# Chunked attention with decay, then an expert-choice top-k feed-forward layer

A Trainium2 kernel in raw Bass, and a series of changes to it. Each change is traced through the code, then its result is given.

The kernel runs in three stages, whose buffers are opened by `c1`, `c2` and `c3`, and within a stage the order between engines is set by hand-placed semaphores. In the second stage TensorE, ScalarE and VectorE walk eight batches in two groups of four heads, sharing eight PSUM banks for projections, transposes, scores and outputs. Within its attention steps VectorE also runs one `find` round per batch, eight rounds in all, each of which takes the eight largest entries of `left` and blanks them with `match_replace`. All of this selection work counts on one semaphore, `topk`, and after the last round `tokens_of_slots` completes `top` and builds `top_t` and `tok_spread`; TensorE transposes `top` and `top_t` into `bank[0]`. The third stage gathers the chosen tokens with one-hot matmuls, runs the experts and scatters the gated results back.

## The inputs

The reference program's inputs, by name, type and shape:

~~~text
L0_attn_x: float32 [8, 256, 128]
L0_attn_Wq: float32 [1024, 128]
L0_attn_Wk: float32 [1024, 128]
L0_attn_Wv: float32 [1024, 128]
L0_attn_Wg: float32 [8, 128]
L0_attn_bg: float32 [8]
L0_attn_Wo: float32 [128, 1024]
L0_attn_qk_gain: float32 []
L0_ffn_gate_w: float32 [128, 8]
L0_ffn_w1: float32 [8, 128, 512]
L0_ffn_w2: float32 [8, 512, 128]
~~~

## The kernel

This version passes the check below. Parts that the changes do not touch are left out, as marked.

~~~python
import math
import concourse.bass as bass
from concourse import mybir
from contextlib import ExitStack
def norm_attention_and_expert_choice_ffn_kernel(
    nc: bass.Bass,
    x: bass.AP,
    Wq: bass.AP,
    Wk: bass.AP,
    Wv: bass.AP,
    Wg: bass.AP,
    bg: bass.AP,
    Wo: bass.AP,
    qk_gain: bass.AP,
    gate_w: bass.AP,
    w1: bass.AP,
    w2: bass.AP,
    out: bass.AP,
):
    fp32 = mybir.dt.float32
    fp32r = mybir.dt.float32r
    fp16 = mybir.dt.float16
# ... lines 23 to 25 left out
    ALU = mybir.AluOpType
    ACT = mybir.ActivationFunctionType
    AX = mybir.AxisListType
    ds = bass.ds
    P = 128
    B, T, D = x.shape
    HT = T // P
    NT = B * HT
    H = Wg.shape[0]
    C = 64
    G = 4
    GW = G * P
    E = gate_w.shape[1]
    F = w1.shape[2]
    FT = F // P
    K = 2 * T // E
    BP = B * K // P
    TOPS = 8
    LN_EPS, RMS_EPS = 1e-5, 1e-6
    NEG = -1.0e30
    UNIT = 2.0 * P
    assert D == P and HT == 2 and T == 4 * C and H == 2 * G and 2 * K == P and B * E == 64 and E == H
    def bc(ap, *shape):
        return ap.broadcast_to(list(shape))
    ctx = ExitStack()
    with ctx:
        def sb(name, shape, dt=fp32):
            return ctx.enter_context(nc.sbuf_tensor(name, shape, dt))
        def sem(name):
            return ctx.enter_context(nc.semaphore(name))
        def sems(name, n):
            return [sem(f"{name}{i}") for i in range(n)]
        bank = [ctx.enter_context(nc.psum_tensor(f"bank{i}", [P, 512], fp32)) for i in range(8)]
# ... lines 59 to 76 left out
        xT_all = front.enter_context(nc.sbuf_tensor("xT_all", [P, B, 2, T], fp32r))
        proj_w = front.enter_context(nc.sbuf_tensor("proj_w", [P, 3, 2, H * P], fp32r))
        left = front.enter_context(nc.sbuf_tensor("left", [B * E, T], fp32))
        emask = front.enter_context(nc.sbuf_tensor("emask", [B * E, E], fp32))
        with ExitStack() as c1:
            def sb1(name, shape, dt=fp32):
                return c1.enter_context(nc.sbuf_tensor(name, shape, dt))
            def sem1(name):
                return c1.enter_context(nc.semaphore(name))
# ... lines 86 to 125 left out
            DVE_TILES = 11
# ... lines 127 to 138 left out
            steps += ["q0", "q1", "k0", "k1", "xTh0", "xTl0", "xTh1", "xTl1", "xTh2", "xTl2", "xTh3", "xTl3"]
            steps += ["z", "zn", "za", "gmax", "gsh", "logg", "gsum", "ginv", "probs", "n0", "n1", "decay", "left"]
            for n, name in enumerate(steps):
                dve_at[name] = n + 1
            @block.sync
            def _(sp):
                x_v = x.rearrange("b (h p) d -> p (b h) d", p=P)
                for m in range(4):
                    sp.dma_start(x_in[:, 4 * m:4 * m + 4, :], x_v[:, 4 * m:4 * m + 4, :]).then_inc(load_x[m], 16)
                sp.dma_start(wq_in[:, :, :], Wq.rearrange("(h p) d -> p h d", p=P)).then_inc(load_q, 16)
                sp.dma_start(wk_in[:, :, :], Wk.rearrange("(h p) d -> p h d", p=P)).then_inc(load_k, 16)
                sp.dma_start(wo_in[:, :], Wo).then_inc(load_o, 16)
                sp.dma_start(wv_in[:, :, :], Wv.rearrange("(h p) d -> p h d", p=P)).then_inc(load_v, 16)
                for loaded in (*load_x, load_q, load_k, load_o, load_v):
                    sp.wait_ge(loaded, 16)
                sp.wait_ge(load_s, 64)
# ... lines 155 to 157 left out
                def done(ins):
                    nonlocal n
                    n += 1
                    ins.then_inc(made, 1)
                    pool.wait_ge(made, n)
# ... lines 163 to 191 left out
                def done(name, ins):
                    nonlocal n
                    n += 1
                    assert act_at[name] == n, name
                    ins.then_inc(a, 1)
# ... lines 197 to 200 left out
                def weight_hi(w, j):
                    name = f"{'qk'[w]}{j}"
                    act.wait_ge(pe_s, pe_at[name])
                    done(name, act.activation(proj_w[:, w, 0, j * GW:(j + 1) * GW], bank[2 + 2 * w + j][:, :], ACT.Copy))
# ... lines 205 to 234 left out
            def _(pe):
                n = 0
                def done(name, ins):
                    nonlocal n
                    n += 1
                    assert pe_at[name] == n, name
                    ins.then_inc(pe_s, 1)
# ... lines 242 to 282 left out
                BH = B * H
                pe.matmul(bank[5][:, 0:BH], later[:, :], by_tile[:, 0], start=True, stop=True)
                pe.matmul(bank[5][:, BH:2 * BH], later[:, :], by_tile[:, 0], start=True, stop=False)
                done("decay", pe.matmul(bank[5][:, BH:2 * BH], whole[:, :], by_tile[:, 1], start=False, stop=True))
                pe.wait_ge(d, dve_at["probs"])
                for t in range(HT):
# ... lines 289 to 292 left out
            def _(dve):
                n = 0
                def done(name, ins):
                    nonlocal n
                    n += 1
                    assert dve_at[name] == n, (name, n)
                    ins.then_inc(d, 1)
                def after(name):
                    dve.wait_ge(d, dve_at[name])
# ... lines 302 to 346 left out
                    src = xT[:, m * 512:(m + 1) * 512].rearrange("p (b t) -> p b t", b=2)
                    hi, lo = xT_all[:, 2 * m:2 * m + 2, 0, :], xT_all[:, 2 * m:2 * m + 2, 1, :]
                    done(f"xTh{m}", dve.tensor_copy(hi, src))
                    after(f"xTh{m}")
                    done(f"xTl{m}", dve.tensor_tensor(lo, src, hi.bitcast(fp32), ALU.subtract))
                dve.wait_ge(pe_s, pe_at["logits"])
                lg = bank[2][:, 0:NT * (H + E)].rearrange("p (t c) -> p t c", t=NT)
                done("z", dve.tensor_tensor(z[:, :, :], lg[:, :, 0:H], bc(bg_in[:, :].unsqueeze(1), P, NT, H), ALU.add))
                after("z")
                done("zn", dve.tensor_scalar(zn[:, :, :], z[:, :, :], -1.0, 0.0, ALU.mult, ALU.max))
                after("zn")
                done("za", dve.scalar_tensor_tensor(out=za[:, :, :], in0=zn[:, :, :], scalar=2.0, in1=z[:, :, :],
                                                    op0=ALU.mult, op1=ALU.add))
                done("gmax", dve.tensor_reduce(gmax[:, :], lg[:, :, H:H + E], AX.X, ALU.max))
                after("gmax")
                done("gsh", dve.tensor_tensor(gsh[:, :, :], lg[:, :, H:H + E], bc(gmax[:, :].unsqueeze(2), P, NT, E),
                                              ALU.subtract))
                dve.wait_ge(a, act_at["zln"])
                done("logg", dve.tensor_tensor(logg[:, :, :], za[:, :, :], zn[:, :, :], ALU.add))
                dve.wait_ge(a, act_at["gexp"])
                done("gsum", dve.reduce_sum(gsum[:, :], gsh[:, :, :], AX.X))
                after("gsum")
                done("ginv", dve.reciprocal(ginv[:, :], gsum[:, :]))
                after("ginv")
                done("probs", dve.tensor_tensor(
                    probs[:, :, :, :].rearrange("p h b e -> p b h e"),
                    gsh[:, :, :].rearrange("p (b h) e -> p b h e", h=HT),
                    bc(ginv[:, :].rearrange("p (b h) -> p b h", h=HT).unsqueeze(3), P, B, HT, E), ALU.mult))
                for j in range(2):
                    dve.wait_ge(a, act_at[f"n{j}"])
                    cols = slice(j * GW, (j + 1) * GW)
                    done(f"n{j}", dve.tensor_tensor(proj_w[:, 2, 1, cols], bank[3 + j][:, :],
                                                    proj_w[:, 2, 0, cols].bitcast(fp32), ALU.subtract))
                dve.wait_ge(a, act_at["decay3"])
                flat = decay[:, :, :, :].rearrange("p b h k -> p (b h k)")
                done("decay", dve.tensor_scalar(flat, flat, cross_c[:, 0:1], None, ALU.mult))
                dve.wait_ge(pe_s, pe_at["probsT"])
                done("left", dve.tensor_copy(left[:, :], bank[6][0:B * E, 0:T]))
                assert n == len(steps)
        NB = 4
        FIND = 8
        with ExitStack() as c2:
            def sb2(name, shape, dt=fp32):
                return c2.enter_context(nc.sbuf_tensor(name, shape, dt))
            def sem2(name):
                return c2.enter_context(nc.semaphore(name))
            def sems2(name, n):
                return [sem2(f"{name}{i}") for i in range(n)]
            xs = sb2("xs", [P, 2, T], fp32r)
            top = sb2("top", [B * E, 2, K])
            top_i = sb2("top_i", [B * E, K], u32)
            best = sb2("best", [B * E, TOPS])
            best_i = sb2("best_i", [B * E, TOPS], u32)
            held = sb2("held", [B * E, 2])
            left_next = sb2("left_next", [B * E, T])
            top_t = sb2("top_t", [B * E, 2, K])
            qk = [sb2(f"qk{i}", [P, NB, GW]) for i in range(2)]
            junk = sb2("junk", [P, NB, G, P])
            ssq = [sb2(f"ssq{i}", [P, NB * G]) for i in range(2)]
            ms = sb2("ms", [P, NB * G])
            eps_c = sb2("eps_c", [P, NB * G])
            three_c = sb2("three_c", [P, NB * G])
            lms = sb2("lms", [P, NB * G])
            r0 = sb2("r0", [P, NB * G])
            nt = sb2("nt", [P, NB * G])
            vS = [sb2(f"vS{i}", [P, HT, GW]) for i in range(2)]
            qT = sb2("qT", [P, 2, G, T], fp16)
            kT = sb2("kT", [P, 2, G, T], fp16)
            sc = sb2("sc", [P, G * HT, C])
            ex = sb2("ex", [P, G * HT, C])
            smax = sb2("smax", [P, G * HT])
            ssum = sb2("ssum", [P, G * HT])
            sinv = sb2("sinv", [P, G * HT])
            AT = sb2("AT", [P, G, 3, P])
            s_zero = sem2("s_zero")
            xs_loaded = sem2("xs_loaded")
            experts_s = sem2("experts_loaded")
            pj = sems2("projected", 6)
            sq = sems2("squared", NB)
            raw = sems2("raw_copied", NB)
            vcp = sems2("v_copied", 2)
            mean = sems2("mean_sq", 2)
            lnm = sems2("ln_mean", 2)
            rsq = sems2("rsqrt", 2)
            newt = sem2("newton")
            nrm = sems2("normalised", 2)
            tr = sems2("transposed", NB)
            hi_s = sems2("hi_copied", NB)
            lo_s = sems2("lo_copied", NB)
            cross_s = sems2("cross_scores", 2)
            diag_s = sem2("chunk_scores")
            masked = sem2("masked")
            maxed = sem2("maxed")
            shifted = sem2("shifted")
# ... lines 441 to 448 left out
            summed_out = sem2("residual_added")
            topk = sem2("topk")
            slots = sem2("slots_turned")
            PJB = [bank[0], bank[1], bank[6]]
            TRB = [bank[2], bank[3]]
            DB, XB, OB = bank[4], bank[5], bank[7]
            block = c2.enter_context(nc.Block())
            @block.sync
            def _(sp):
                src = xT_all[:, :, :, :].bitcast(fp32).rearrange("p b c t -> p b (c t)")
                dst = xs[:, :, :].bitcast(fp32).rearrange("p c t -> p (c t)")
                sp.dma_start(dst, src[:, 2, :]).then_inc(xs_loaded, 16)
                sp.dma_start(w1_in[:, :, :], w1.rearrange("e d f -> d e f")).then_inc(experts_s, 16)
                sp.dma_start(w2_in[:, :, :], w2.rearrange("e (f p) d -> p (e f) d", p=P)).then_inc(experts_s, 16)
                with sp.Fori(3, B) as b:
                    sp.wait_ge(pj[5], 2 * b)
                    sp.dma_start(dst, src[:, ds(b, 1), :].rearrange("p o t -> p (o t)")).then_inc(xs_loaded, 16)
                sp.wait_ge(xs_loaded, 16 * (B - 2))
                sp.wait_ge(experts_s, 32)
            @block.tensor
            def _(pe):
                def project(b, g, k, fresh=False):
                    u = 2 * b + g
                    if isinstance(b, int) and b < 2:
# ... lines 473 to 484 left out
                    mm.then_inc(pj[k], 1)
                def turn(b, g, k, fresh=False):
                    u = 2 * b + g
                    pe.wait_ge(nrm[k // 2], u + 1)
                    if k >= 2:
                        pe.wait_ge(lo_s[k - 2], u + 1)
                    elif not fresh:
                        pe.wait_ge(lo_s[k + 2], u)
                    for h in range(G):
                        mm = pe.transpose(TRB[k % 2][:, h * P:(h + 1) * P], qk[g][:, k, h * P:(h + 1) * P], ident[:, :])
                    mm.then_inc(tr[k], 1)
                PARTS = ((1, 0), (0, 1), (0, 0))
                def cross(b, g, n, fresh=False):
                    u = 2 * b + g
                    if n == 0:
# ... lines 500 to 512 left out
                    mm.then_inc(cross_s[n], 1)
                def chunk(b, g, fresh=False):
                    if not fresh:
                        pe.wait_ge(at_s, 2 * b + g)
                    for h in range(G):
                        for t in range(HT):
                            for c in range(2):
                                o = t * P + c * C
                                for m, (a_, b_) in enumerate(PARTS):
                                    mm = pe.matmul(DB[c * C:(c + 1) * C, (h * HT + t) * C:(h * HT + t + 1) * C],
                                                   qT[:, a_, h, o:o + C], kT[:, b_, h, o:o + C],
                                                   start=(m == 0), stop=(m == 2))
                    mm.then_inc(diag_s, 1)
                def turn_attn(b, g):
                    pe.wait_ge(attn_s, 2 * b + g + 1)
                    for h in range(G):
                        mm = pe.transpose(DB[:, h * P:(h + 1) * P], ex[:, h * HT:(h + 1) * HT, :].rearrange("p t s -> p (t s)"),
                                          ident[:, :])
                    mm.then_inc(ta, 1)
                def values(b, g, h, fresh=False):
                    u = 2 * b + g
                    if h == 0:
# ... lines 535 to 540 left out
                        mm = pe.matmul(OB[:, dst * D:(dst + 1) * D], AT[:, h, blk, :],
                                       vS[g][:, src, h * P:(h + 1) * P], start=(g == 0 and h == 0 and n == 0),
                                       stop=(g == 1 and h == G - 1 and n > 0), skip_group_check=True)
                    if h == G - 1:
                        mm.then_inc(av, 1)
                def step(b, g, first=False, last=False, fresh1=False):
                    nb, ng = (b, 1) if g == 0 else (b + 1, 0)
                    pb, pg = (b, 0) if g == 1 else (b - 1, 1)
                    turn(b, g, 0, first)
                    if not last:
                        project(nb, ng, 0)
                    turn(b, g, 1, first)
                    if not last:
                        project(nb, ng, 1)
                    turn(b, g, 2)
                    if not last:
                        project(nb, ng, 2)
                    if not first:
                        turn_attn(pb, pg)
                    turn(b, g, 3)
                    if not last:
                        project(nb, ng, 3)
                        project(nb, ng, 4)
                    if not first:
                        for h in range(G):
                            values(pb, pg, h, fresh1)
                    if not last:
                        project(nb, ng, 5)
                    cross(b, g, 0, first)
                    chunk(b, g, first)
                    cross(b, g, 1)
                for k in range(6):
                    project(0, 0, k, fresh=True)
                step(0, 0, first=True)
                step(0, 1, fresh1=True)
                step(1, 0)
                with pe.Fori(1, B - 1) as j:
                    step(j, 1)
                    step(j + 1, 0)
                step(B - 1, 1, last=True)
                pe.wait_ge(topk, FIND * (K // TOPS) + 2)
                pe.transpose(bank[0][:, 0:B * E], top[:, :, :].rearrange("p a k -> p (a k)"), ident[0:B * E, 0:B * E])
                pe.transpose(bank[0][:, 64:64 + B * E], top_t[:, :, :].rearrange("p a k -> p (a k)"),
                             ident[0:B * E, 0:B * E]).then_inc(slots, 1)
                turn_attn(B - 1, 1)
                for h in range(G):
                    values(B - 1, 1, h)
            @block.scalar
            def _(act):
                def square(b, g, k, fresh=False):
                    u = 2 * b + g
                    act.wait_ge(pj[k], u + 1)
                    if not fresh:
                        act.wait_ge(sq[k], u)
                        act.wait_ge(nrm[k // 2], u - 1)
                    for h in range(G):
                        ins = act.activation(junk[:, k, h, :], PJB[k % 3][:, h * P:(h + 1) * P], ACT.Square,
                                             accum_out=ssq[g][:, k * G + h:k * G + h + 1])
                    ins.then_inc(sq[k], 1)
                def rsqrt(b, g, t):
                    u = 2 * b + g
                    cols = slice(t * 2 * G, (t + 1) * 2 * G)
                    act.wait_ge(mean[t], u + 1)
                    act.activation(lms[:, cols], ms[:, cols], ACT.Ln, scale=1.0 / P).then_inc(lnm[t], 1)
                    act.wait_ge(lnm[t], u + 1)
                    act.activation(r0[:, cols], lms[:, cols], ACT.Exp, scale=-0.5).then_inc(rsq[t], 1)
                def hi(b, g, k):
                    dst = (qT, kT)[k % 2][:, 0, :, (k // 2) * P:(k // 2 + 1) * P]
                    act.wait_ge(tr[k], 2 * b + g + 1)
                    act.activation(dst, TRB[k % 2][:, :].rearrange("p (h t) -> p h t", h=G), ACT.Copy)\
                       .then_inc(hi_s[k], 1)
                def value(b, g, t, fresh=False):
                    u = 2 * b + g
                    act.wait_ge(pj[NB + t], u + 1)
                    if not fresh:
                        act.wait_ge(av, u - 1)
                    act.activation(vS[g][:, t, :], PJB[1 + t][:, :], ACT.Copy).then_inc(vcp[t], 1)
                def exps(b, g):
                    act.wait_ge(shifted, 2 * b + g + 1)
                    act.activation(ex[:, :, :], sc[:, :, :], ACT.Exp).then_inc(exped, 1)
                def attn_T(b, g):
                    act.wait_ge(ta, 2 * b + g + 1)
                    for t in range(HT):
                        for c in range(2):
                            rows = slice(c * C, (c + 1) * C)
                            ins = act.activation(AT[rows, :, t, rows],
                                                 DB[t * C:(t + 1) * C, :].rearrange("p (h c) -> p h c", h=G)[:, :, rows],
                                                 ACT.Copy)
                    ins.then_inc(at_s, 1)
                def step(b, g, first=False, last=False, fresh=False):
                    nb, ng = (b, 1) if g == 0 else (b + 1, 0)
                    pb, pg = (b, 0) if g == 1 else (b - 1, 1)
                    hi(b, g, 0)
                    if not first:
                        exps(pb, pg)
                    if not last:
                        square(nb, ng, 0, fresh)
                    hi(b, g, 1)
                    if not last:
                        square(nb, ng, 1, fresh)
                        rsqrt(nb, ng, 0)
                    if not first:
                        attn_T(pb, pg)
                    hi(b, g, 2)
                    hi(b, g, 3)
                    if not last:
                        square(nb, ng, 2, fresh)
                        square(nb, ng, 3, fresh)
                        value(nb, ng, 0, fresh)
                        rsqrt(nb, ng, 1)
                        value(nb, ng, 1, fresh)
# ... lines 652 to 662 left out
                with act.Fori(1, B - 1) as j:
                    step(j, 1)
                    step(j + 1, 0)
                step(B - 1, 1, last=True)
                exps(B - 1, 1)
                attn_T(B - 1, 1)
# ... lines 669 to 699 left out
            def _(dve):
                def raw_copy(b, g, k):
                    dve.wait_ge(sq[k], 2 * b + g + 1)
                    dve.tensor_copy(qk[g][:, k, :], PJB[k % 3][:, :]).then_inc(raw[k], 1)
                def lo(b, g, k):
                    cols = slice((k // 2) * P, (k // 2 + 1) * P)
                    w = (qT, kT)[k % 2]
                    dve.wait_ge(hi_s[k], 2 * b + g + 1)
                    dve.tensor_tensor(w[:, 1, :, cols], TRB[k % 2][:, :].rearrange("p (h t) -> p h t", h=G),
                                      w[:, 0, :, cols], ALU.subtract).then_inc(lo_s[k], 1)
                def softmax_shift(b, g):
                    u = 2 * b + g
                    dve.wait_ge(diag_s, u + 1)
                    dve.scalar_tensor_tensor(out=sc[:, :, :], in0=DB[:, :].rearrange("p (h s) -> p h s", s=C),
                                             scalar=score_c[:, 0:1], in1=bc(causal[:, :].unsqueeze(1), P, G * HT, C),
                                             op0=ALU.mult, op1=ALU.add).then_inc(masked, 1)
                    dve.wait_ge(masked, u + 1)
                    dve.tensor_reduce(smax[:, :], sc[:, :, :], AX.X, ALU.max).then_inc(maxed, 1)
                    dve.wait_ge(maxed, u + 1)
                    dve.tensor_tensor(sc[:, :, :], sc[:, :, :], bc(smax[:, :].unsqueeze(2), P, G * HT, C),
                                      ALU.subtract).then_inc(shifted, 1)
                def softmax_norm(b, g):
                    u = 2 * b + g
                    dve.wait_ge(exped, u + 1)
                    dve.reduce_sum(ssum[:, :], ex[:, :, :], AX.X).then_inc(summed, 1)
                    dve.wait_ge(summed, u + 1)
                    dve.reciprocal(sinv[:, :], ssum[:, :]).then_inc(inverted, 1)
                    dve.wait_ge(inverted, u + 1)
                    dve.tensor_tensor(ex[:, :, :], ex[:, :, :], bc(sinv[:, :].unsqueeze(2), P, G * HT, C), ALU.mult)\
                       .then_inc(attn_s, 1)
                def cross_weights(b, g, n):
                    dve.wait_ge(cross_s[n], 2 * b + g + 1)
                    src = XB[:, :].rearrange("p (h t) -> p h t", h=2)
                    heads = slice(2 * n, 2 * n + 2)
                    ends = XB[0:C, :].rearrange("p (h k t) -> p h k t", h=2, t=C)[:, :, 0:4:3, :]
                    dve.tensor_scalar(AT[0:C, heads, 0:2, C:P], ends, cross_c[0:C, 0:1], None, ALU.mult)
                    w = decay[:, ds(b, 1), g * G + 2 * n:g * G + 2 * n + 2, :].rearrange("p o h k -> p (o h) k")
                    dve.tensor_tensor(AT[:, heads, 2, :].rearrange("p h (k t) -> p h k t", k=2),
                                      src[:, :, C:3 * C].rearrange("p h (k t) -> p h k t", k=2),
                                      bc(w.unsqueeze(3), P, 2, 2, C), ALU.mult).then_inc(crossed[n], 1)
                def residual(b):
                    dve.wait_ge(av, 2 * b + 2)
                    rows = x_in[:, ds(HT * b, HT), :].rearrange("p h d -> p (h d)")
                    dve.tensor_tensor(rows, rows, OB[:, 0:T], ALU.add).then_inc(summed_out, 1)
                def find(r):
                    if not isinstance(r, int) or r:
                        dve.wait_ge(topk, FIND * r - 3)
                        dve.tensor_copy(top[:, 0, ds((r - 1) * TOPS, TOPS)], best[:, :]).then_inc(topk, 1)
                        dve.tensor_copy(top_i[:, ds((r - 1) * TOPS, TOPS)], best_i[:, :]).then_inc(topk, 1)
                        dve.tensor_copy(left[:, :], left_next[:, :]).then_inc(topk, 1)
                        dve.wait_ge(topk, FIND * r)
                    dve.tensor_copy(held[:, 0:1], left[:, 0:1]).then_inc(topk, 1)
                    dve.max(best[:, :], left[:, :]).then_inc(topk, 1)
                    dve.wait_ge(topk, FIND * r + 2)
                    dve.tensor_copy(held[:, 1:2], best[:, 0:1]).then_inc(topk, 1)
                    dve.max_index(best_i[:, :], best[:, :], left[:, :]).then_inc(topk, 1)
                    dve.match_replace(left_next[:, :], best[:, :], left[:, :], -1.0).then_inc(topk, 1)
                def tokens_of_slots():
                    done = FIND * (K // TOPS)
                    dve.wait_ge(topk, done - 3)
                    dve.tensor_copy(top[:, 0, (K // TOPS - 1) * TOPS:], best[:, :]).then_inc(topk, 1)
                    dve.tensor_copy(top_i[:, (K // TOPS - 1) * TOPS:], best_i[:, :]).then_inc(topk, 1)
                    dve.wait_ge(topk, done - 1)
                    dve.tensor_copy(top[:, 1, :], top[:, 0, :]).then_inc(topk, 1)
                    dve.tensor_copy(top_t[:, 0, :], top_i[:, :]).then_inc(topk, 1)
                    dve.tensor_copy(top_t[:, 1, :], top_i[:, :]).then_inc(topk, 1)
                    dve.wait_ge(topk, done + 2)
                    dve.tensor_tensor(
                        tok_spread[:, :].rearrange("p (e k) -> p e k", e=E), bc(top_t[:, 0, :].unsqueeze(1), B * E, E, K),
                        bc(emask[:, :].unsqueeze(2), B * E, E, K), ALU.mult).then_inc(topk, 1)
                def slot_rows():
                    dve.wait_ge(slots, 1)
                    for dst, at in ((slot_gate, 0), (slot_tok, 64)):
                        for odd in range(2):
                            rows = slice(odd * K, (odd + 1) * K)
                            src = bank[0][rows, at:at + B * E].rearrange("p (bp o e) -> p o e bp", o=2, e=E)[:, odd]
                            dve.tensor_scalar(dst[rows, :, :], src, float(T * odd * (at > 0)), None, ALU.add)
                def step(b, g, first=False, last=False):
                    nb, ng = (b, 1) if g == 0 else (b + 1, 0)
                    pb, pg = (b, 0) if g == 1 else (b - 1, 1)
                    if not first:
                        softmax_shift(pb, pg)
                    lo(b, g, 0)
                    if not first:
                        softmax_norm(pb, pg)
                    lo(b, g, 1)
                    if not last:
                        raw_copy(nb, ng, 0)
                    if not last:
                        raw_copy(nb, ng, 1)
                    if not first:
                        cross_weights(pb, pg, 1)
                    lo(b, g, 2)
                    lo(b, g, 3)
                    if not last:
                        raw_copy(nb, ng, 2)
                        raw_copy(nb, ng, 3)
                    if g == 1:
                        find(b)
                    if g == 0 and not first:
                        residual(pb)
                    if last:
                        tokens_of_slots()
                    cross_weights(b, g, 0)
                dve.wait_ge(s_zero, 4)
                for k in range(NB):
                    raw_copy(0, 0, k)
# ... lines 807 to 809 left out
                with dve.Fori(1, B - 1) as j:
                    step(j, 1)
                    step(j + 1, 0)
                step(B - 1, 1, last=True)
                softmax_shift(B - 1, 1)
                cross_weights(B - 1, 1, 1)
# ... lines 816 to 819 left out
        with ExitStack() as c3:
            def sb3(name, shape, dt=fp32):
                return c3.enter_context(nc.sbuf_tensor(name, shape, dt))
            def sem3(name):
                return c3.enter_context(nc.semaphore(name))
            def sems3(name, n):
                return [sem3(f"{name}{i}") for i in range(n)]
            NSLOT = B * K
# ... lines 828 to 856 left out
            ACC = bank[0:4]
            UPB = [bank[4], bank[5]]
            YB = [bank[6], bank[7]]
# ... lines 860 to 862 left out
            def _(sp):
                for m in range(4):
                    sp.wait_ge(res_s, m + 1)
                    sp.dma_start(out_v[:, 4 * m:4 * m + 4, :], x_in[:, 4 * m:4 * m + 4, :]).then_inc(out_s, 16)
                sp.wait_ge(out_s, 64)
            @block.tensor
            def _(pe):
                def ask(j, k, first=False):
                    if not first:
                        pe.wait_ge(spread, 2 * j + k - 1)
                    pe.matmul(bank[k][:, :], pick_b[:, ds(2 * j + k, 1), :].rearrange("p o t -> p (o t)"),
                              tok_spread[:, :], start=True, stop=True).then_inc(asked, 1)
                def gather(j, k, first=False):
                    b = 2 * j + k
                    pe.wait_ge(hot, b + 1)
                    if not first:
                        pe.wait_ge(gath_l, b - 1)
                    for n, (rows, t) in enumerate(((xn_l, 0), (xn_l, 1), (xn_h, 0), (xn_h, 1))):
                        mm = pe.matmul(bank[2 + k][:, :], rows[:, ds(HT * b + t, 1), :].rearrange("p o d -> p (o d)"),
                                       onehot[k][:, t, :], start=(n == 0), stop=(n == 3))
                    mm.then_inc(gath, 1)
# ... lines 884 to 895 left out
                def ups(e, par, j):
                    pe.wait_ge(w1l_s[par], j + 1)
                    for f in range(FT):
                        if f >= 2:
                            pe.wait_ge(gelu[f - 2], e + 1)
                        elif not isinstance(e, int) or e:
                            pe.wait_ge(gelu[f + 2], e)
                        for n, (a_, b_) in enumerate(((1, 0), (0, 1), (0, 0))):
                            mm = pe.matmul(UPB[f % 2][:, :], w1_hl[par][:, a_, f * P:(f + 1) * P],
                                           picked[:, b_, ds(e, 1), :].rearrange("p o s -> p (o s)"),
                                           start=(n == 0), stop=(n == 2))
                        mm.then_inc(up[f], 1)
                def downs(e, par, j):
                    pe.wait_ge(gelu[FT - 1], e + 1)
                    if not isinstance(e, int) or e >= 2:
                        pe.wait_ge(gated, e - 1)
                    for s in range(BP):
                        for f in range(FT):
                            mm = pe.matmul(YB[par][:, s * D:(s + 1) * D], hid[par][:, f, s * P:(s + 1) * P],
                                           w2_in[:, ds(FT * e + f, 1), :].rearrange("p o d -> p (o d)"), start=(f == 0), stop=(f == FT - 1))
                    mm.then_inc(down, 1)
                def scatter(e, par, first=False):
                    pe.wait_ge(y_lo, e + 1)
                    pe.wait_ge(back_s, BP * e + BP)
                    for s in range(BP):
                        for n in (1, 0):
                            mm = pe.matmul(ACC[s][:, :], y_hl[par][:, n, s, :], back[par][:, s, :],
                                           start=(first and n == 1), stop=True, skip_group_check=True)
                    mm.then_inc(scat, 1)
# ... lines 925 to 950 left out
            def _(act):
                def copy_tokens(j, k, first=False):
                    act.wait_ge(asked, 2 * j + k + 1)
                    if not first:
                        act.wait_ge(hot, 2 * j + k - 1)
                    act.activation(tok_bc[k][:, :], bank[k][:, :], ACT.Copy).then_inc(spread, 1)
                def gathered_hi(j, k):
                    b = 2 * j + k
                    act.wait_ge(gath, b + 1)
                    act.activation(picked[:, 0, :, ds(K * b, K)], bank[2 + k][:, :].rearrange("p (e s) -> p e s", e=E),
                                   ACT.Copy).then_inc(gath_h, 1)
                for k in range(2):
# ... lines 963 to 967 left out
                for k in range(2):
                    gathered_hi(B // 2 - 1, k)
                def gelus(j, first=False):
                    for par in range(2):
                        e = 2 * j + par
                        for f in range(FT):
                            act.wait_ge(up[f], e + 1)
                            if f == 0 and not first:
                                act.wait_ge(down, e - 1)
                            act.activation(hid[par][:, f, :], UPB[f % 2][:, :], ACT.Gelu_apprx_tanh)\
                               .then_inc(gelu[f], 1)
# ... lines 979 to 985 left out
            def _(pool):
                for e in range(2):
                    pool.tensor_copy(w1_hl[e][:, 0, :], w1_in[:, e, :]).then_inc(w1h_s[e], 1)
                    pool.wait_ge(w1h_s[e], 1)
                    pool.tensor_tensor(w1_hl[e][:, 1, :], w1_in[:, e, :], w1_hl[e][:, 0, :].bitcast(fp32),
                                       ALU.subtract).then_inc(w1l_s[e], 1)
            @block.vector
            def _(dve):
                def split_w1(par, j):
                    dve.wait_ge(up[FT - 1], 2 * j + par - 1)
                    src = w1_in[:, ds(2 * j + par, 1), :].rearrange("p o f -> p (o f)")
                    dve.tensor_copy(w1_hl[par][:, 0, :], src).then_inc(w1h_s[par], 1)
                    dve.wait_ge(w1h_s[par], j + 1)
                    dve.tensor_tensor(w1_hl[par][:, 1, :], src, w1_hl[par][:, 0, :].bitcast(fp32),
                                      ALU.subtract).then_inc(w1l_s[par], 1)
                def onehots(j, k, first=False):
                    b = 2 * j + k
                    dve.wait_ge(spread, b + 1)
                    if not first:
                        dve.wait_ge(gath, b - 1)
                    for t in range(HT):
                        ins = dve.tensor_scalar(onehot[k][:, t, :], tok_bc[k][:, :], tok_col[:, t:t + 1], None,
                                                ALU.is_equal)
                    ins.then_inc(hot, 1)
                def gathered_lo(j, k):
                    b = 2 * j + k
                    dve.wait_ge(gath_h, b + 1)
                    dve.tensor_tensor(picked[:, 1, :, ds(K * b, K)],
                                      bank[2 + k][:, :].rearrange("p (e s) -> p e s", e=E),
                                      picked[:, 0, :, ds(K * b, K)].bitcast(fp32), ALU.subtract).then_inc(gath_l, 1)
                for k in range(2):
                    onehots(0, k, first=True)
# ... lines 1018 to 1021 left out
                for k in range(2):
                    gathered_lo(B // 2 - 1, k)
                def expert(e, par, j, peel=False, last=False):
                    for s in range(BP):
                        if s == 0 and not peel:
                            dve.wait_ge(scat, e - 1)
                        dve.tensor_scalar(back[par][:, s, :], tok_row[:, :],
                                          slot_tok[:, ds(e, 1), s:s + 1].rearrange("p o k -> p (o k)"), None,
                                          ALU.is_equal).then_inc(back_s, 1)
                    if not last:
                        split_w1(par, j + 1)
                    dve.wait_ge(down, e + 1)
                    dve.tensor_tensor(y[par][:, :, :], YB[par][:, :].rearrange("p (s d) -> p s d", s=BP),
                                      bc(slot_gate[:, ds(e, 1), :].rearrange("p o s -> p (o s)").unsqueeze(2), P, BP, D),
                                      ALU.mult).then_inc(gated, 1)
                    dve.wait_ge(gated, e + 1)
# ... lines 1038 to 1046 left out
                for par in range(2):
                    expert(E - 2 + par, par, E // 2 - 1, last=True)
                for m in range(4):
                    dve.wait_ge(moe_t, m + 1)
# ... lines 1051 to 1053 left out
_INS = ['L0_attn_x', 'L0_attn_Wq', 'L0_attn_Wk', 'L0_attn_Wv', 'L0_attn_Wg', 'L0_attn_bg', 'L0_attn_Wo',
        'L0_attn_qk_gain', 'L0_ffn_gate_w', 'L0_ffn_w1', 'L0_ffn_w2']
_OUTS = [((8, 256, 128), 'float32')]
def kernel(**inputs):
# ... lines 1058 to 1060 left out
    from concourse.bass_utils import run_bass_kernel_spmd as _run
    nc = _bacc.Bacc("TRN2", target_bir_lowering=False, num_devices=1)
    arrays, args = {}, []
    for name in _INS:
# ... lines 1065 to 1068 left out
        args.append(nc.dram_tensor(f"in_{name}_dram", a.shape, _mybir.dt.from_np(a.dtype), kind="ExternalInput").ap())
    for i, (shape, dtype) in enumerate(_OUTS):
        dt = _mybir.dt.from_np(_np.dtype(dtype))
        args.append(nc.dram_tensor(f"out_{i}_dram", shape, dt, kind="ExternalOutput").ap())
# ... lines 1073 to 1077 left out
~~~

## The check

Each version is built for the chip and then run in the instruction-level simulator with its race detector on. The run must end, and the outputs must be finite and agree with the reference within bounds. A version can fail by a data race (a PSUM bank conflict among them), a semaphore race, a deadlock, NaN or inf, wrong values, a read of memory that it has not written, or a refusal by the build. The simulator fills memory that was never written with NaN and refuses most reads of bytes that still belong to an earlier tile.

## Change 1, to the kernel above

~~~diff
--- before.py
+++ after.py
@@ -384,7 +384,7 @@
                 done("left", dve.tensor_copy(left[:, :], bank[6][0:B * E, 0:T]))
                 assert n == len(steps)
         NB = 4
-        FIND = 8
+        FIND = 6
         with ExitStack() as c2:
             def sb2(name, shape, dt=fp32):
                 return c2.enter_context(nc.sbuf_tensor(name, shape, dt))
@@ -397,7 +397,6 @@
             top_i = sb2("top_i", [B * E, K], u32)
             best = sb2("best", [B * E, TOPS])
             best_i = sb2("best_i", [B * E, TOPS], u32)
-            held = sb2("held", [B * E, 2])
             left_next = sb2("left_next", [B * E, T])
             top_t = sb2("top_t", [B * E, 2, K])
             qk = [sb2(f"qk{i}", [P, NB, GW]) for i in range(2)]
@@ -578,7 +577,7 @@
                     step(j, 1)
                     step(j + 1, 0)
                 step(B - 1, 1, last=True)
-                pe.wait_ge(topk, FIND * (K // TOPS) + 2)
+                pe.wait_ge(topk, FIND * (K // TOPS) + 3)
                 pe.transpose(bank[0][:, 0:B * E], top[:, :, :].rearrange("p a k -> p (a k)"), ident[0:B * E, 0:B * E])
                 pe.transpose(bank[0][:, 64:64 + B * E], top_t[:, :, :].rearrange("p a k -> p (a k)"),
                              ident[0:B * E, 0:B * E]).then_inc(slots, 1)
@@ -742,28 +741,24 @@
                     rows = x_in[:, ds(HT * b, HT), :].rearrange("p h d -> p (h d)")
                     dve.tensor_tensor(rows, rows, OB[:, 0:T], ALU.add).then_inc(summed_out, 1)
                 def find(r):
+                    n = FIND * r
                     if not isinstance(r, int) or r:
-                        dve.wait_ge(topk, FIND * r - 3)
-                        dve.tensor_copy(top[:, 0, ds((r - 1) * TOPS, TOPS)], best[:, :]).then_inc(topk, 1)
-                        dve.tensor_copy(top_i[:, ds((r - 1) * TOPS, TOPS)], best_i[:, :]).then_inc(topk, 1)
-                        dve.tensor_copy(left[:, :], left_next[:, :]).then_inc(topk, 1)
-                        dve.wait_ge(topk, FIND * r)
-                    dve.tensor_copy(held[:, 0:1], left[:, 0:1]).then_inc(topk, 1)
+                        dve.wait_ge(topk, n)
                     dve.max(best[:, :], left[:, :]).then_inc(topk, 1)
-                    dve.wait_ge(topk, FIND * r + 2)
-                    dve.tensor_copy(held[:, 1:2], best[:, 0:1]).then_inc(topk, 1)
+                    dve.wait_ge(topk, n + 1)
                     dve.max_index(best_i[:, :], best[:, :], left[:, :]).then_inc(topk, 1)
                     dve.match_replace(left_next[:, :], best[:, :], left[:, :], -1.0).then_inc(topk, 1)
+                    dve.tensor_copy(top[:, 0, ds(r * TOPS, TOPS)], best[:, :]).then_inc(topk, 1)
+                    dve.wait_ge(topk, n + 3)
+                    dve.tensor_copy(top_i[:, ds(r * TOPS, TOPS)], best_i[:, :]).then_inc(topk, 1)
+                    dve.tensor_copy(left[:, :], left_next[:, :]).then_inc(topk, 1)
                 def tokens_of_slots():
                     done = FIND * (K // TOPS)
-                    dve.wait_ge(topk, done - 3)
-                    dve.tensor_copy(top[:, 0, (K // TOPS - 1) * TOPS:], best[:, :]).then_inc(topk, 1)
-                    dve.tensor_copy(top_i[:, (K // TOPS - 1) * TOPS:], best_i[:, :]).then_inc(topk, 1)
-                    dve.wait_ge(topk, done - 1)
+                    dve.wait_ge(topk, done)
                     dve.tensor_copy(top[:, 1, :], top[:, 0, :]).then_inc(topk, 1)
                     dve.tensor_copy(top_t[:, 0, :], top_i[:, :]).then_inc(topk, 1)
                     dve.tensor_copy(top_t[:, 1, :], top_i[:, :]).then_inc(topk, 1)
-                    dve.wait_ge(topk, done + 2)
+                    dve.wait_ge(topk, done + 3)
                     dve.tensor_tensor(
                         tok_spread[:, :].rearrange("p (e k) -> p e k", e=E), bc(top_t[:, 0, :].unsqueeze(1), B * E, E, K),
                         bc(emask[:, :].unsqueeze(2), B * E, E, K), ALU.mult).then_inc(topk, 1)
~~~

The change drops `held` and its copies, makes each `find` round save `best`, `best_i` and `left_next` itself under six `topk` increments, and renumbers the waits. Two things are to be checked: whether every `topk` wait in `find` covers the writes and reads that the next instruction depends on, and whether the tensor engine's wait is reached only after `top` and both halves of `top_t` are written.

Round r of `find` starts at `n = FIND * r`, which is 6r, and adds six to `topk`: `max` makes 6r+1, `max_index` 6r+2, `match_replace` 6r+3, the copy into `top` 6r+4, those into `top_i` and `left` 6r+5 and 6r+6. VectorE's queue is strict FIFO, as the Trainium skill's page "PSUM — Partial Sum Buffer" states. `dve.wait_ge(topk, n + 1)` therefore puts `best` before its readers. `dve.wait_ge(topk, n + 3)` puts `best_i` and `left_next` before their copies, and the last reads of `left` before its overwrite. The next round's `dve.wait_ge(topk, n)` covers all six, so nothing is reused before it is saved.

Eight rounds give 48, which is `done`, and `dve.wait_ge(topk, done)` covers the last copies. The copies into `top[:, 1, :]`, `top_t[:, 0, :]` and `top_t[:, 1, :]` make 49, 50 and 51. TensorE waits for `FIND * (K // TOPS) + 3`, 6·8 + 3 = 51, so both transposes read finished data.

Verdict: it passes the check.

Result: the version passed the check.

## Change 2, to the kernel above

This one passes the check and is taken as given; a later change starts from it.

~~~diff
--- before.py
+++ after.py
@@ -578,7 +578,7 @@
                     step(j, 1)
                     step(j + 1, 0)
                 step(B - 1, 1, last=True)
-                pe.wait_ge(topk, FIND * (K // TOPS) + 2)
+                pe.wait_ge(topk, 3 * (K // TOPS) + 3)
                 pe.transpose(bank[0][:, 0:B * E], top[:, :, :].rearrange("p a k -> p (a k)"), ident[0:B * E, 0:B * E])
                 pe.transpose(bank[0][:, 64:64 + B * E], top_t[:, :, :].rearrange("p a k -> p (a k)"),
                              ident[0:B * E, 0:B * E]).then_inc(slots, 1)
~~~

## Change 3, on top of change 1

~~~diff
--- before.py
+++ after.py
@@ -758,7 +758,7 @@
                     dve.tensor_copy(top[:, 1, :], top[:, 0, :]).then_inc(topk, 1)
                     dve.tensor_copy(top_t[:, 0, :], top_i[:, :]).then_inc(topk, 1)
                     dve.tensor_copy(top_t[:, 1, :], top_i[:, :]).then_inc(topk, 1)
-                    dve.wait_ge(topk, done + 3)
+                    dve.wait_ge(topk, done + 2)
                     dve.tensor_tensor(
                         tok_spread[:, :].rearrange("p (e k) -> p e k", e=E), bc(top_t[:, 0, :].unsqueeze(1), B * E, E, K),
                         bc(emask[:, :].unsqueeze(2), B * E, E, K), ALU.mult).then_inc(topk, 1)
~~~

The change lowers the vector engine's `topk` wait before the `tok_spread` product from `done + 3` to `done + 2`. Two things are to be checked: whether `done + 2` implies that the copy into `top_t[:, 0, :]`, which the product reads, has finished, and whether the tensor engine's wait for `FIND * (K // TOPS) + 3` still implies that `top_t[:, 1, :]` is written.

In `tokens_of_slots`, `done` is 6·8 = 48, and `dve.wait_ge(topk, done)` precedes three copies that add one each. The copy into `top[:, 1, :]` makes 49, the copy into `top_t[:, 0, :]` 50 and the copy into `top_t[:, 1, :]` 51, in that order on VectorE's strict FIFO queue. The product reads `bc(top_t[:, 0, :].unsqueeze(1), B * E, E, K)` and `emask`, and writes only `tok_spread`. It does not touch `top_t[:, 1, :]`. The threshold 50 is the count that the copy into `top_t[:, 0, :]` makes, so the half that the product reads is written.

TensorE waits for `FIND * (K // TOPS) + 3`, which is 51. The product makes 52, and it stands behind the copy into `top_t[:, 1, :]` on the same queue, so its increment cannot take the place of that copy's. A count of 51 therefore means that `top[:, 1, :]` and both halves of `top_t` are written. The total reaches 52, so both thresholds are met.

Verdict: it passes the check.

Result: the version passed the check.

## Change 4, to the kernel above

~~~diff
--- before.py
+++ after.py
@@ -384,7 +384,7 @@
                 done("left", dve.tensor_copy(left[:, :], bank[6][0:B * E, 0:T]))
                 assert n == len(steps)
         NB = 4
-        FIND = 8
+        FIND = 6
         with ExitStack() as c2:
             def sb2(name, shape, dt=fp32):
                 return c2.enter_context(nc.sbuf_tensor(name, shape, dt))
~~~

The change sets `FIND` to 6 and leaves the instructions and increments of `find` and `tokens_of_slots` as they are. Two things are to be checked: whether the `topk` waits in `find` cover the preceding `max`, `max_index` and `match_replace` in every round, and whether the waits in `tokens_of_slots` and on the tensor engine are reached only after `top` and `top_t` are written.

Round 0 of `find` adds five to `topk`: the copy into `held[:, 0:1]` makes 1, `max` 2, the copy into `held[:, 1:2]` 3, `max_index` 4, `match_replace` 5. Round 1 opens with `dve.wait_ge(topk, FIND * r - 3)`, now only 3. `step` has by then run `softmax_shift`, which waits on `masked`, raised by a later instruction of the same FIFO queue, so round 0 is over.

The copies into `top`, `top_i` and `left` then make 6, 7 and 8. `dve.wait_ge(topk, FIND * r)` asks for 6, which the copy into `top` supplies. The next line, `dve.tensor_copy(held[:, 0:1], left[:, 0:1])`, reads `left`, whose writer is the eighth increment and is not covered. The Trainium skill's page "VectorE: DVE Perf Modes" states that the DRAIN does not make a same-engine read-after-write safe.

`tokens_of_slots` waits for 45, 47 and 50 where the `FIND` of eight gave 61, 63 and 66, and TensorE for 50 where it gave 66. These stand after round 7, so the unordered read of `left` in round 1 is met first.

Verdict: it fails with a data race.

Result: the version failed with a data race.

~~~text
RaceCondition: Single-core race (core 0)
READ(left) without proper synchronization with prior op WRITE(left) which is DVE instruction #157, but this READ is only synchronized with DVE instructions through #155.
Prior Instruction I-1966 : DVE TensorCopy out=[dt.float32@left_set:[[256, 64], [1, 256]]] in=[dt.float32@left_next_set:[[256, 64], [1, 256]]]  update:S[topk]++1
Current Instruction I-1968 : DVE TensorCopy wait:S[topk]>=R[DVE_tmp_1949] out=[dt.float32@held_set:[[2, 64], [1, 1]]] in=[dt.float32@left_set:[[256, 64], [1, 1]]]  update:S[topk]++1
~~~

## Change 5, to the kernel above

~~~diff
--- before.py
+++ after.py
@@ -384,7 +384,7 @@
                 done("left", dve.tensor_copy(left[:, :], bank[6][0:B * E, 0:T]))
                 assert n == len(steps)
         NB = 4
-        FIND = 8
+        FIND = 6
         with ExitStack() as c2:
             def sb2(name, shape, dt=fp32):
                 return c2.enter_context(nc.sbuf_tensor(name, shape, dt))
@@ -397,7 +397,7 @@
             top_i = sb2("top_i", [B * E, K], u32)
             best = sb2("best", [B * E, TOPS])
             best_i = sb2("best_i", [B * E, TOPS], u32)
-            held = sb2("held", [B * E, 2])
+            held = sb2("held", [B * E, 1])
             left_next = sb2("left_next", [B * E, T])
             top_t = sb2("top_t", [B * E, 2, K])
             qk = [sb2(f"qk{i}", [P, NB, GW]) for i in range(2)]
@@ -741,17 +741,18 @@
                     dve.wait_ge(av, 2 * b + 2)
                     rows = x_in[:, ds(HT * b, HT), :].rearrange("p h d -> p (h d)")
                     dve.tensor_tensor(rows, rows, OB[:, 0:T], ALU.add).then_inc(summed_out, 1)
-                def find(r):
+                def keep(r):
+                    dve.tensor_copy(top[:, 0, ds(r * TOPS, TOPS)], best[:, :]).then_inc(topk, 1)
+                    dve.wait_ge(topk, FIND * r + 4)
+                    dve.tensor_copy(top_i[:, ds(r * TOPS, TOPS)], best_i[:, :]).then_inc(topk, 1)
+                def find(r, last=False):
                     if not isinstance(r, int) or r:
                         dve.wait_ge(topk, FIND * r - 3)
-                        dve.tensor_copy(top[:, 0, ds((r - 1) * TOPS, TOPS)], best[:, :]).then_inc(topk, 1)
-                        dve.tensor_copy(top_i[:, ds((r - 1) * TOPS, TOPS)], best_i[:, :]).then_inc(topk, 1)
                         dve.tensor_copy(left[:, :], left_next[:, :]).then_inc(topk, 1)
-                        dve.wait_ge(topk, FIND * r)
-                    dve.tensor_copy(held[:, 0:1], left[:, 0:1]).then_inc(topk, 1)
+                        keep(r - 1)
                     dve.max(best[:, :], left[:, :]).then_inc(topk, 1)
-                    dve.wait_ge(topk, FIND * r + 2)
-                    dve.tensor_copy(held[:, 1:2], best[:, 0:1]).then_inc(topk, 1)
+                    dve.wait_ge(topk, FIND * r + 1)
+                    dve.tensor_copy(held[:, :], best[:, 0:1])
                     dve.max_index(best_i[:, :], best[:, :], left[:, :]).then_inc(topk, 1)
                     dve.match_replace(left_next[:, :], best[:, :], left[:, :], -1.0).then_inc(topk, 1)
                 def tokens_of_slots():
~~~

The change sets `FIND` to 6, moves the saving of `best` and `best_i` into `keep`, and reduces `held` to one uncounted copy. Two things are to be checked: whether `keep`'s copy out of `best` is ordered before the `max` that overwrites `best`, and whether `topk` rises so that the waits in `find`, `keep` and `tokens_of_slots` each cover what they guard.

Round 0 adds three to `topk`: `max` makes 1, `max_index` 2, `match_replace` 3, and the `held` copy adds none. In round 1 `dve.wait_ge(topk, FIND * r - 3)` asks for 3 and the copy into `left` makes 4. `keep(r - 1)` then copies `best` into `top`, making 5, waits with `dve.wait_ge(topk, FIND * r + 4)` for 4, since its r is 0, and copies `best_i`, making 6. `dve.max(best[:, :], left[:, :])` follows with no wait. The count of 4 covers the copy into `left` but not the fifth increment, whose instruction reads `best`. So `max` overwrites `best` with that read unordered: a data race.

The Trainium skill's page "PSUM — Partial Sum Buffer" calls VectorE's queue strict FIFO, but the check does not count queue order alone as ordering two VectorE compute instructions when the later one overwrites what the earlier one reads.

The other counts fit. `max` makes 7, which `FIND * r + 1` asks for. Round 7 ends at 45, `done - 3`, and the later copies meet 47 and 50.

Verdict: it fails with a data race.

Result: the version failed with a data race.

~~~text
RaceCondition: Single-core race (core 0)
WRITE(best) without proper synchronization with prior op READ(best) which is DVE instruction #155, but this WRITE is only synchronized with DVE instructions through #154.
Prior Instruction I-1954 : DVE TensorCopy out=[dt.float32@top_set:R[DVE_tmp_1961][[128, 64], [1, 8]]] in=[dt.float32@best_set:[[8, 64], [1, 8]]]  update:S[topk]++1
Current Instruction I-1971 : DVE Max out=[dt.float32@best_set:[[8, 64], [1, 8]]] in=[dt.float32@left_set:[[256, 64], [1, 256]]]  update:S[topk]++1
~~~

## Change 6, on top of change 2

~~~diff
--- before.py
+++ after.py
@@ -578,7 +578,7 @@
                     step(j, 1)
                     step(j + 1, 0)
                 step(B - 1, 1, last=True)
-                pe.wait_ge(topk, 3 * (K // TOPS) + 3)
+                pe.wait_ge(topk, FIND * (K // TOPS) + 3)
                 pe.transpose(bank[0][:, 0:B * E], top[:, :, :].rearrange("p a k -> p (a k)"), ident[0:B * E, 0:B * E])
                 pe.transpose(bank[0][:, 64:64 + B * E], top_t[:, :, :].rearrange("p a k -> p (a k)"),
                              ident[0:B * E, 0:B * E]).then_inc(slots, 1)
~~~

The change sets the tensor engine's `topk` threshold before the two slot transposes to `FIND * (K // TOPS) + 3`, with `FIND` at eight. Two things are to be checked: whether the vector engine reaches that count without needing anything the tensor engine issues after the wait, and whether the count implies that `top` and both halves of `top_t` are written.

Round 0 of `find` adds five to `topk` and rounds 1 to 7 add eight each, 61 in all. `tokens_of_slots` adds six: the copies into `top` and `top_i` make 62 and 63, the one into `top[:, 1, :]` 64, the two into `top_t` 65 and 66, the product 67. The threshold is 8·8 + 3 = 67. The waits on the way are 53, 56 and 58 in `find(7)` and 61, 63 and 66 after it, each supplied by VectorE instructions ahead of it. Earlier in that `step`, `diag_s` and `cross_s` come from TensorE's preceding `step`, `exped` comes from ScalarE's `exps`, which follows `shifted`, and `lo` depends through `hi_s` and `tr` on `turn`, which TensorE issues before its wait. `slots`, raised after the wait, is needed only by `slot_rows`, so no circle forms.

The 67th increment belongs to the product, which stands last in `tokens_of_slots` and itself waits for `done + 2`, 66. By that count `top[:, 0, :]`, `top[:, 1, :]` and both halves of `top_t` are written. Both transposes thus read finished data.

Verdict: it passes the check.

Result: the version passed the check.
